# A change to a kernel

A Trainium2 kernel in raw Bass. Each change is traced through the code before it is run; then its result is given, and at the end why.

## The inputs

From the reference program:

~~~python
kernel_name = 'mk_gnn_ffn_d1_gnn_r32_0107b0'
~~~

The reference program's inputs, by name, type and shape:

~~~text
x: float32 [625, 256]
src: int32 [20000]
dst: int32 [20000]
L0_gnn_W0: float32 [512, 256]
L0_gnn_b0: float32 [256]
L0_gnn_W1: float32 [512, 256]
L0_gnn_b1: float32 [256]
L0_gnn_W2: float32 [512, 256]
L0_gnn_b2: float32 [256]
L0_gnn_Wf: float32 [1024, 256]
L0_gnn_bf: float32 [256]
L0_ffn_Wg: float32 [256, 8]
L0_ffn_bg: float32 [8]
L0_ffn_W1: float32 [8, 256, 512]
L0_ffn_b1: float32 [8, 512]
L0_ffn_W2: float32 [8, 512, 256]
L0_ffn_b2: float32 [8, 256]
~~~

## The kernel

This version passes the check below. Parts that the changes do not touch are left out, as marked.

~~~python
import concourse.bass as bass
from concourse import mybir
from contextlib import ExitStack
import numpy as np
NODES = 625
EDGES = 20000
D = 256
LEVELS = 3
EXPERTS = 8
HID = 512
EPS = 1e-5
P = 128
NT = -(-NODES // P)
NPAD = NT * P
LAST = NODES - (NT - 1) * P
KC = D // P
HC = HID // P
EP = 125
ET = EDGES // EP
EH = 2
EQ = ET // EH
assert EP * ET == EDGES and EQ * EH == ET and EQ <= P
CT = 4
CHUNKS = ET // CT
UNROLL = 4
TURNS = CHUNKS // UNROLL
WD = 36
AW = NPAD + WD
MAX_PASSES = -(-NODES // WD)
LOW = 32
BR = LOW + LEVELS + 1
KEY = 1024
assert 2 * CT * EP < 4096
SEGMENTS = [0, 2, 4, 6, 8, TURNS]
assert len(SEGMENTS) == NT + 1
MAX_TILES = (2 * NODES + EXPERTS * (P - 1)) // P
MIN_PAIRS = -(-2 * NODES // (2 * P))
MAX_PAIRS = -(-MAX_TILES // 2)
SLOT_TILES = 2 * (MAX_PAIRS + 2)
SPARE = 2 * NPAD
def build(nc, x, src, dst, W, B, Wf, bf, Wg, bg, W1, b1, W2, b2, out):
    f32, f32r = mybir.dt.float32, mybir.dt.float32r
    bf16, i32, i16, u32 = mybir.dt.bfloat16, mybir.dt.int32, mybir.dt.int16, mybir.dt.uint32
    ALU = mybir.AluOpType
    ACT = mybir.ActivationFunctionType
    AX = mybir.AxisListType
    ds = bass.ds
    y_rows = nc.dram_tensor("y_rows", [SPARE + P, D], f32, kind="Internal").ap()
    ctx = ExitStack()
    with ctx:
        def sb(name, shape, dt, scope=ctx):
            return scope.enter_context(nc.sbuf_tensor(name, shape, dt))
        def sem(name):
            return ctx.enter_context(nc.semaphore(name))
# ... lines 55 to 60 left out
        ident = sb("ident", [P, P], f32)
# ... lines 62 to 72 left out
        gnn = ExitStack()
        w_stage = sb("w_stage", [P, 3, KC, D], f32, gnn)
        w_hi = sb("w_hi", [P, 2, KC, 3 * D], f32r, gnn)
        w_lo = sb("w_lo", [P, 2, KC, 3 * D], f32r, gnn)
        b_rows = sb("b_rows", [BR, D], f32, gnn)
        b_split = sb("b_split", [BR, D], f32r, gnn)
        row_pick = sb("row_pick", [BR, LEVELS + 1, P], f32r, gnn)
        a_f = sb("a_f", [P, NT, AW], f32, gnn)
        a_hi = sb("a_hi", [P, NT, AW], f32r, gnn)
        rdeg = sb("rdeg", [P, NPAD], f32, gnn)
        dg_f = sb("dg_f", [P, NT, P], f32, gnn)
        dg_hi = sb("dg_hi", [P, NT, P], f32r, gnn)
        ht_f = sb("ht_f", [P, KC, NPAD], f32, gnn)
        ht_hi = sb("ht_hi", [P, KC, NPAD], f32r, gnn)
        ht_lo = sb("ht_lo", [P, KC, NPAD], f32r, gnn)
        ys_hi = sb("ys_hi", [P, NT, 2 * D], f32r, gnn)
        ys_lo = sb("ys_lo", [P, NT, 2 * D], f32r, gnn)
        xn = x1_sb
        src_nat = sb("src_nat", [EQ, EH, EP], i32, gnn)
        dst_nat = sb("dst_nat", [EQ, EH, EP], i32, gnn)
        dst_chunk = sb("dst_chunk", [CHUNKS, CT * EP], i32, gnn)
        hi_nat = sb("hi_nat", [EQ, EH, EP], i32, gnn)
        lo_nat = sb("lo_nat", [EQ, EH, EP], i32, gnn)
# ... lines 96 to 172 left out
        bank = [ctx.enter_context(nc.psum_tensor(f"bank{i}", [P, 512], f32)) for i in range(2)]
        cnt_ps = ctx.enter_context(nc.psum_tensor("cnt_ps", [P, 1024], f32))
        bank += [cnt_ps[:, 0:512], cnt_ps[:, 512:1024]]
        bank += [ctx.enter_context(nc.psum_tensor("bank4", [P, 512], f32))]
        g_ps = [ctx.enter_context(nc.psum_tensor(f"g_ps{i}", [P, 512], f32)) for i in range(3)]
        def g_tile(t):
            return g_ps[t // 2][:, (t % 2) * D:(t % 2) * D + D]
# ... lines 180 to 191 left out
        b_ready = sem("b_ready")
# ... lines 193 to 203 left out
        var_ready = sem("var_ready")
        std_ready = sem("std_ready")
        xn_ready = sem("xn_ready")
        xn_t_done = sem("xn_t_done")
        ht_hi_done = sem("ht_hi_done")
        ht_f_done = sem("ht_f_done")
        ht_ready = sem("ht_ready")
        turn_ready = sem("turn_ready")
        hot_chunk = sem("hot_chunk")
        chunk_free = sem("chunk_free")
        chunk_done = sem("chunk_done")
        a_written = sem("a_written")
        meta_ready = sem("meta_ready")
        a_complete = sem("a_complete")
        a_added = sem("a_added")
        a_added_pool = sem("a_added_pool")
        cnt_done = sem("cnt_done")
        dg_done = sem("dg_done")
        ys_done = sem("ys_done")
        ys_hi_done = sem("ys_hi_done")
        ys_ready = sem("ys_ready")
        z_done = sem("z_done")
        g_done = sem("g_done")
        x1_ready = sem("x1_ready")
# ... lines 228 to 256 left out
        out_ready = sem("out_ready")
        out_stored = sem("out_stored")
        block = ctx.enter_context(nc.Block())
        x_rows = x[0:(NT - 1) * P, :].rearrange("(t p) d -> p t d", p=P)
        HALVES = [(0, 3 * P), (3 * P, NPAD)]
        Z_OUT = [(h, c) for h in range(2) for c in range(KC)]
        def ys_bank(l, t):
            return (4, 2, 3)[t % 3] if l == 0 else (4, 0)[t % 2]
        DVE_ADDS = 3
        def gather_ps():
            return bank[0].rearrange("p (k s) -> p k s", k=KC)
        def pairs(eng):
            return eng.value_load(pairs_i[0:1, 0:1], min_val=MIN_PAIRS, max_val=MAX_PAIRS)
        def expert_of(eng, s):
            return eng.value_load(owner_i[0:1, ds(s, 1)], min_val=0, max_val=EXPERTS - 1)
        def pane(c):
            return bank[c % 2][:, 0:NT * WD].rearrange("p (n w) -> p n w", n=NT)
        def pass_end(eng):
            return eng.value_load(meta_i[0:1, 0:1], min_val=2, max_val=MAX_PASSES + 1)
        def general(eng):
            return eng.value_load(meta_i[0:1, 1:2], min_val=0, max_val=1)
        def window_start(eng, c):
            return eng.value_load(base_i[0:1, ds(c, 1)], min_val=0, max_val=NPAD)
        @block.sync
        def _(sp):
# ... lines 282 to 288 left out
            for i, b in enumerate(B + [bf]):
                for row in (i, LOW + i):
                    sp.dma_start(b_rows[row:row + 1, :], b.unsqueeze(0)).then_inc(small_in, 16)
            for l in range(LEVELS + 1):
                if l:
                    sp.wait_ge(w_split, l)
                if l < LEVELS:
                    sp.dma_start(w_stage[:, 0:2, :, :],
                                 W[l].rearrange("(h k p) d -> p h k d", h=2, k=KC)).then_inc(w_in[l], 16)
                sp.dma_start(w_stage[:, 2, :, :],
                             Wf[l * D:(l + 1) * D, :].rearrange("(k p) d -> p k d", k=KC)).then_inc(w_in[l], 16)
            sp.dma_start(wg_sb[:], Wg.rearrange("(k p) e -> p k e", k=KC)).then_inc(ffn_w_in, 16)
            sp.dma_start(bg_row[:], bg.unsqueeze(0)).then_inc(ffn_w_in, 16)
            for e in range(EXPERTS):
                sp.dma_start(w1_sb[:, e, :, :], W1[e].rearrange("(k p) h -> p k h", k=KC)).then_inc(ffn_w_in, 16)
                sp.dma_start(w2_sb[:, e, :, :], W2[e].rearrange("(k p) d -> p k d", k=HC)).then_inc(ffn_w_in, 16)
            sp.wait_ge(x1_ready, NT)
# ... lines 306 to 321 left out
        def _(pool):
            n = [0]
            def chain(ins):
                n[0] += 1
                ins.then_inc(pool_chain, 1)
                pool.wait_ge(pool_chain, n[0])
# ... lines 328 to 332 left out
            pool.iota(iota_lo[:], pattern=[[1, P], [0, CT]], base=0, channel_multiplier=0,
                      allow_small_or_imprecise_dtypes=True).then_inc(consts, 1)
            pool.iota(iota_key[:].rearrange("p (n w) i -> p n w i", n=NT),
                      pattern=[[KEY, NT], [1, WD], [0, CT]], base=0, channel_multiplier=0,
                      allow_small_or_imprecise_dtypes=True).then_inc(consts, 1)
            pool.iota(steps[:], pattern=[[WD, MAX_PASSES]], base=0, channel_multiplier=0,
                      allow_small_or_imprecise_dtypes=True).then_inc(consts, 1)
            pool.memset(ones_rowf[:], 1.0).then_inc(consts, 1)
            pool.memset(ones_sq[:].bitcast(f32), 1.0).then_inc(consts, 1)
            pool.memset(ones_bf[:], 1.0).then_inc(consts, 1)
            chain(pool.memset(tri_bf[:], 0.0))
            pool.affine_select(out=tri_bf[:], in_=tri_bf[:], compare_op=ALU.is_ge, fill=1.0, base=0,
                               pattern=[[-1, P]], channel_multiplier=1).then_inc(consts, 1)
            pool.memset(a_hi[:].bitcast(f32), 0.0).then_inc(a_zeroed, 1)
            pool.memset(a_f[:], 0.0).then_inc(a_zeroed, 1)
            pool.wait_ge(consts, 1)
            pool.tensor_tensor(row_pick[:], ident[0:BR, 0:LEVELS + 1].unsqueeze(2).broadcast_to((BR, LEVELS + 1, P)),
                               ident[0:BR, LOW:LOW + LEVELS + 1].unsqueeze(2).broadcast_to((BR, LEVELS + 1, P)),
                               ALU.add).then_inc(b_ready, 1)
            pool.wait_ge(small_in, 16 * 2 * (LEVELS + 1))
            chain(pool.tensor_copy(b_split[:], b_rows[:]))
            pool.tensor_tensor(b_split[LOW:, :], b_rows[LOW:, :], b_split[LOW:, :].bitcast(f32), ALU.subtract)\
                .then_inc(b_ready, 1)
            pool.wait_ge(b_ready, 2)
            def split_weights(l):
                r = l % 2
                pool.wait_ge(w_in[l], 32 if l < LEVELS else 16)
                if l >= 2:
                    pool.wait_ge(z_done if l - 2 < LEVELS else g_done, 4 * (l - 1))
                parts = [(2, w_stage[:, 2, :, :])]
                if l < LEVELS:
                    chain(pool.tensor_tensor(w_stage[:, 0, :, :], w_stage[:, 0, :, :], w_stage[:, 1, :, :], ALU.subtract))
                    parts = [(0, w_stage[:, 1, :, :]), (1, w_stage[:, 0, :, :]), (2, w_stage[:, 2, :, :])]
                for i, part in parts:
                    pool.tensor_copy(w_hi[:, r, :, i * D:(i + 1) * D], part).then_inc(pool_chain, 1)
                    n[0] += 1
                pool.wait_ge(pool_chain, n[0])
                for i, part in parts:
                    pool.tensor_tensor(w_lo[:, r, :, i * D:(i + 1) * D], part,
                                       w_hi[:, r, :, i * D:(i + 1) * D].bitcast(f32), ALU.subtract)\
                        .then_inc(pool_chain, 1)
                    n[0] += 1
                pool.wait_ge(pool_chain, n[0])
                pool.sem_inc(w_split, 1)
# ... lines 377 to 385 left out
            pool.iota(iota_e[:], pattern=[[0, NT], [1, EXPERTS]], base=0, channel_multiplier=0,
                      allow_small_or_imprecise_dtypes=True).then_inc(ffn_consts, 1)
            pool.iota(node_id[:], pattern=[[P, NT]], base=0, channel_multiplier=1,
                      allow_small_or_imprecise_dtypes=True).then_inc(ffn_consts, 1)
            pool.memset(zeros_e[:], 0.0).then_inc(ffn_consts, 1)
            pool.iota(row_id[:], pattern=[[NPAD, 2], [P, NT]], base=1, channel_multiplier=1,
                      allow_small_or_imprecise_dtypes=True).then_inc(ffn_consts, 1)
            pool.iota(iota_s[:], pattern=[[1, SLOT_TILES]], base=0, channel_multiplier=0,
                      allow_small_or_imprecise_dtypes=True).then_inc(ffn_consts, 1)
            pool.iota(iota_p[:], pattern=[[1, P]], base=0, channel_multiplier=0,
                      allow_small_or_imprecise_dtypes=True).then_inc(ffn_consts, 1)
            pool.iota(spare_row[:], pattern=[[0, 1]], base=SPARE + 1, channel_multiplier=1,
                      allow_small_or_imprecise_dtypes=True).then_inc(ffn_consts, 1)
            pool.sem_inc(y_landed, 2)
            pool.wait_ge(rows_ready, 1)
            n_pairs = pairs(pool)
            with pool.Fori(0, n_pairs) as p:
                pool.tensor_copy(row_now[:], row_of[:, ds(p * 2, 2)]).then_inc(row_taken, 1)
                pool.wait_ge(row_taken, p + 1)
                for h in range(2):
                    pool.wait_ge(y_ready, p * 2 + (h + 2))
                    pool.sem_inc(pool_turn, 1)
                    pool.indirect_dma_start(
                        out=y_rows, out_offset=bass.IndirectOffsetOnAxis(ap=row_now[:, h:h + 1], axis=0),
                        in_=y_sb[:, h, :], in_offset=None).then_inc(y_scattered, 16)
                    pool.wait_ge(y_scattered, (p * 2 + (h + 1)) * 16)
                    pool.sem_inc(y_landed, 1)
            pool.sem_inc(all_scattered, 1)
        @block.scalar
        def _(act):
            act.wait_ge(var_ready, 1)
            act.activation(std[:], var_eps[:], ACT.Sqrt).then_inc(std_ready, 1)
            for i, (h, c) in enumerate(Z_OUT):
                act.wait_ge(xn_t_done, i + 1)
                a, b = HALVES[h]
                act.copy(ht_hi[:, c, a:b], bank[i][:, 0:b - a]).then_inc(ht_hi_done, 1)
            def ys_upper(l, t):
                n = l * NT + t
                act.wait_ge(ys_done, n + 1)
                act.copy(ys_hi[:, t, :], bank[ys_bank(l, t)][:, :]).then_inc(ys_hi_done, 1)
            def write_turn(matrices, turn, g, summed, first):
                for c in range(UNROLL):
                    start = window_start(act, g * UNROLL + c)
                    act.wait_ge(a_written, turn * UNROLL + (c + 2))
                    act.wait_ge(summed, first + (c + 1))
                    act.copy(matrices[c % 2][:, :, ds(start, WD)], pane(c)).then_inc(a_written, 1)
            act.wait_ge(a_zeroed, 2)
            act.wait_ge(base_ready, 1)
# ... lines 434 to 442 left out
                    act.wait_ge(base_ready, v + 1)
                    act.sem_inc(pass_begun, 1)
                    with act.Fori(0, TURNS) as g:
                        write_turn((a_f, a_f), v * TURNS + g, g, chunk_done, ((v - 1) * TURNS + g) * UNROLL)
            act.drain().then_inc(a_complete, 1)
            ys_upper(0, NT - 1)
            for l in range(LEVELS):
                if l:
                    for t in range(NT):
                        ys_upper(l, t)
                for i, (h, c) in enumerate(Z_OUT):
                    act.wait_ge(ht_f_done, 4 * l + i + 1)
                    a, b = HALVES[h]
                    act.copy(ht_hi[:, c, a:b], ht_f[:, c, a:b]).then_inc(ht_hi_done, 1)
            act.wait_ge(var_ready, 2)
            act.activation(std[:], var_eps[:], ACT.Sqrt).then_inc(std_ready, 1)
            act.wait_ge(std_ready, 2)
            act.activation(warm[:], std[:], ACT.Gelu)
            for i in range(NT):
                act.wait_ge(x2_t_ps, i + 1)
                act.copy(x2_t[:, :, i * P:(i + 1) * P],
                         bank[i % 2][:, 0:D].rearrange("p (k s) -> p k s", k=KC)).then_inc(x2_t_ready, 1)
            act.wait_ge(x2_ready, NT)
            act.copy(x2_hi[:], x2[:]).then_inc(x2_hi_done, 1)
            def gathered_x(p):
                act.wait_ge(gathered, p + 1)
                act.copy(xt[:], gather_ps()).then_inc(xt_ready, 1)
            def gelu(s):
                act.wait_ge(pre_ready, s + 1)
                act.activation(h_act[:], h_pre[:], ACT.Gelu).then_inc(act_ready, 1)
            def h_transposed(s):
                act.wait_ge(t_done, s + 1)
                act.copy(h_t[:], bank[2].rearrange("p (k s) -> p k s", k=HC)).then_inc(h_t_ready, 1)
            gathered_x(0)
            gelu(0)
# ... lines 478 to 485 left out
        def _(dve):
            n = [0]
            def chain(ins):
                n[0] += 1
                ins.then_inc(vec, 1)
                dve.wait_ge(vec, n[0])
            def layer_norm_stats(tile_of, round_):
# ... lines 493 to 497 left out
                chain(last)
                dve.tensor_scalar(var_eps[:], mv[:, :, 1], EPS, None, ALU.add).then_inc(var_ready, 1)
                dve.wait_ge(std_ready, round_)
                chain(dve.reciprocal(rstd[:], std[:]))
# ... lines 502 to 521 left out
            cols = bank[0][0:EP, 0:2 * ET].rearrange("p (a t) -> p a t", a=2)
            dve.tensor_copy(edge_rel[:, 0, :], cols[:, 0, :]).then_inc(edge_col_done, 1)
            dve.tensor_copy(edge_key[:], cols[:, 1, :]).then_inc(edge_col_done, 1)
            dve.wait_ge(span_ps, 1)
            chain(dve.tensor_copy(span_bc[:], bank[1][:, 0:2 * CHUNKS].rearrange("p (a c) -> p a c", a=2)))
            def set_windows():
                dve.tensor_tensor(edge_rel[:, 1, :].rearrange("p (c i) -> p c i", i=CT),
                                  edge_key[:].rearrange("p (c i) -> p c i", i=CT),
                                  span_bc[0:EP, 0, :].unsqueeze(2).broadcast_to((EP, CHUNKS, CT)), ALU.subtract)
                dve.tensor_copy(base_i[:], span_bc[0:1, 0, :]).then_inc(base_ready, 1)
# ... lines 532 to 541 left out
            dve.tensor_copy(meta_i[:], meta[:]).then_inc(meta_ready, 1)
            dve.wait_ge(x_in, 32)
            layer_norm_stats(lambda t: x_sb[:, t, :], 1)
            for t in range(NT):
                dve.tensor_scalar(xn[:, t, :], x_sb[:, t, :], mv[:, t, 0:1], rstd[:, t:t + 1],
                                  ALU.subtract, ALU.mult).then_inc(xn_ready, 1)
            def ht_lower(i, upper_of):
                h, c = Z_OUT[i % 4]
                a, b = HALVES[h]
                dve.wait_ge(ht_hi_done, i + 1)
                dve.tensor_tensor(ht_lo[:, c, a:b], upper_of, ht_hi[:, c, a:b].bitcast(f32),
                                  ALU.subtract).then_inc(ht_ready, 1)
            def ys_lower(l, t):
                k = l * NT + t
                dve.wait_ge(ys_hi_done, k + 1)
                dve.tensor_tensor(ys_lo[:, t, :], bank[ys_bank(l, t)][:, :], ys_hi[:, t, :].bitcast(f32),
                                  ALU.subtract).then_inc(ys_ready, 1)
            for i, (h, c) in enumerate(Z_OUT):
                a, b = HALVES[h]
                ht_lower(i, bank[i][:, 0:b - a])
            def hot_turn(turn, g):
                dve.tensor_copy(edge_turn[:], edge_rel[:, :, ds(g * (UNROLL * CT), UNROLL * CT)])\
                    .then_inc(turn_ready, 1)
                dve.wait_ge(turn_ready, turn + 1)
                for c in range(0, UNROLL, 2):
                    dve.wait_ge(chunk_free, turn * UNROLL + (c + 2))
                    pair = edge_turn[:, :, c * CT:(c + 2) * CT].rearrange("p a (c i) -> p a c i", i=CT)
                    dve.tensor_tensor(hot_lo[:, c:c + 2, :, :],
                                      iota_lo[0:EP].unsqueeze(1).broadcast_to((EP, 2, P, CT)),
                                      pair[:, 0].unsqueeze(2).broadcast_to((EP, 2, P, CT)), ALU.is_equal)
                    dve.tensor_tensor(hot_key[:, c:c + 2, :, :],
                                      iota_key[0:EP].unsqueeze(1).broadcast_to((EP, 2, NT * WD, CT)),
                                      pair[:, 1].unsqueeze(2).broadcast_to((EP, 2, NT * WD, CT)), ALU.is_equal)\
                        .then_inc(hot_chunk, 2)
                dve.wait_ge(hot_chunk, turn * UNROLL + UNROLL)
# ... lines 577 to 584 left out
            with dve.If(general(dve) > 0):
                with dve.Fori(1, pass_end(dve)) as v:
                    dve.wait_ge(a_written, v * CHUNKS + 2)
                    dve.sem_inc(pass_begun, 1)
                    with dve.If(v < 2):
                        dve.memset(a_f[:], 0.0).then_inc(a_zeroed, 1)
                        dve.wait_ge(a_zeroed, 3)
                    set_windows()
# ... lines 593 to 596 left out
                    dve.tensor_scalar(span_bc[:, 0, :], span_bc[:, 0, :], float(WD), float(NPAD),
                                      ALU.add, ALU.min).then_inc(window_moved, 1)
                    dve.wait_ge(window_moved, v)
            dve.wait_ge(a_complete, 1)
            for u in range(DVE_ADDS):
                dve.tensor_tensor(a_hi[:, u, :], a_hi[:, u, :].bitcast(f32), a_f[:, u, :], ALU.add).then_inc(a_added, 1)
            for t in (NT - 2, NT - 1):
                ys_lower(0, t)
            dve.wait_ge(cnt_done, 1)
            cnt = cnt_ps[:, 0:NPAD]
            dve.tensor_tensor(dg_f[:], cnt.rearrange("p (t m) -> p t m", t=NT),
                              ident[:].unsqueeze(1).broadcast_to((P, NT, P)), ALU.mult).then_inc(dg_done, 1)
            dve.tensor_scalar(rdeg[:], cnt, 1.0, None, ALU.max).then_inc(dg_done, 1)
            dve.wait_ge(dg_done, 2)
            dve.tensor_copy(dg_hi[:], dg_f[:]).then_inc(dg_done, 1)
            chain(dve.reciprocal(rdeg[:], rdeg[:]))
            for l in range(LEVELS):
                if l:
                    for t in range(NT):
                        ys_lower(l, t)
                for i, (h, c) in enumerate(Z_OUT):
                    a, b = HALVES[h]
                    dve.wait_ge(z_done, 4 * l + i + 1)
                    dve.scalar_tensor_tensor(ht_f[:, c, a:b], bank[i][:, 0:b - a], 0.0, rdeg[:, a:b],
                                             ALU.max, ALU.mult).then_inc(ht_f_done, 1)
                    ht_lower(4 * (l + 1) + i, ht_f[:, c, a:b])
            for t in range(NT):
                dve.wait_ge(g_done, t // 2 + 1)
                dve.tensor_tensor(x1_sb[:, t, :], g_tile(t), x_sb[:, t, :], ALU.add).then_inc(x1_ready, 1)
            dve.wait_ge(x1_ready, NT)
            layer_norm_stats(lambda t: x1_sb[:, t, :], 2)
            for t in range(NT):
                dve.tensor_scalar(x2[:, t, :], x1_sb[:, t, :], mv[:, t, 0:1], rstd[:, t:t + 1],
                                  ALU.subtract, ALU.mult).then_inc(x2_ready, 1)
            dve.wait_ge(ffn_consts, 7)
            chain(dve.tensor_scalar(valid[:], node_id[:], float(NODES), None, ALU.is_lt))
            chain(dve.tensor_tensor(row_id[:], row_id[:], valid[:].unsqueeze(1).broadcast_to((P, 2, NT)), ALU.mult))
            dve.wait_ge(x2_hi_done, 1)
            dve.tensor_tensor(x2_lo[:], x2[:], x2_hi[:].bitcast(f32), ALU.subtract).then_inc(x2_lo_done, 1)
            dve.wait_ge(score_ps, 1)
            chain(dve.tensor_copy(score[:], bank[4][:, 0:NT * EXPERTS].rearrange("p (t e) -> p t e", t=NT)))
# ... lines 638 to 679 left out
            def take_pair(p):
                dve.tensor_copy(pair_pos[:], hot_pos[:, ds(p * 2, 2), :]).then_inc(pair_taken, 1)
            def one_hot(p):
                dve.wait_ge(pair_taken, p + 1)
                for h in range(2):
                    last = dve.tensor_tensor(hot_slot[:, :, h * P:(h + 1) * P],
                                             iota_p[:].unsqueeze(1).broadcast_to((P, NT, P)),
                                             pair_pos[:, h, :].unsqueeze(2).broadcast_to((P, NT, P)), ALU.is_equal)
                last.then_inc(hot_ready, 1)
                dve.wait_ge(hot_ready, p + 1)
            def add_b1(s, e):
                dve.wait_ge(up_done, s + 1)
                dve.wait_ge(act_ready, s)
                dve.tensor_tensor(h_pre[:], bank[1][:, :], b1_bc[:, ds(e, 1), :], ALU.add).then_inc(pre_ready, 1)
            def add_b2(s, h, e):
                dve.wait_ge(y_landed, s + 1)
                dve.wait_ge(down_done, s + 1)
                dve.tensor_tensor(y_sb[:, h, :], bank[3][:, 0:D], b2_bc[:, ds(e, 1), :], ALU.add).then_inc(y_ready, 1)
            dve.tensor_copy(pair_pos[:], hot_pos[:, 0:2, :]).then_inc(pair_taken, 1)
            one_hot(0)
# ... lines 700 to 719 left out
            dve.wait_ge(up_done, 1)
            dve.tensor_tensor(h_pre[:], bank[1][:, :], b1_bc[:, ds(e, 1), :], ALU.add).then_inc(pre_ready, 1)
            dve.wait_ge(row_ps, 1)
            rows_1 = bank[4][:, 0:SLOT_TILES]
            chain(dve.tensor_scalar(unused[:], rows_1, 0.0, spare_row[:], ALU.is_equal, ALU.mult))
            dve.scalar_tensor_tensor(row_of[:], rows_1, -1.0, unused[:], ALU.add, ALU.add).then_inc(rows_ready, 1)
            dve.sem_inc(y_ready, 1)
            with dve.Fori(0, pairs(dve)) as p:
# ... lines 728 to 743 left out
        def _(pe):
            def exact3(out_, lhs, rhs, first, last):
                (lh, ll), (rh, rl) = lhs, rhs
                pe.matmul(out_, lh, rh, start=first, stop=False, skip_group_check=True)
                pe.matmul(out_, lh, rl, start=False, stop=False, skip_group_check=True)
                return pe.matmul(out_, ll, rh, start=False, stop=last, skip_group_check=True)
# ... lines 750 to 758 left out
            pe.matmul(bank[1][:, 0:2 * CHUNKS], ones_sq[0:CHUNKS, :].bitcast(f32),
                      span_diag[:].rearrange("q a c -> q (a c)"), start=True, stop=True).then_inc(span_ps, 1)
            pe.wait_ge(edge_t_done, 1)
            for i, (h, c) in enumerate(Z_OUT):
# ... lines 763 to 765 left out
                if i == 1:
                    pe.wait_ge(base_ready, 1)
                for t in range(a // P, b // P):
                    pe.wait_ge(xn_ready, t + 1)
                    last = pe.transpose(bank[i][:, t * P - a:(t + 1) * P - a], xn[:, t, c * P:(c + 1) * P], ident[:])
                last.then_inc(xn_t_done, 1)
            def ys_product(l, t):
                r, cols, o = l % 2, slice(t * P, (t + 1) * P), bank[ys_bank(l, t)]
                for k in range(KC):
                    exact3(o[:, :], (ht_hi[:, k, cols], ht_lo[:, k, cols]),
                           (w_hi[:, r, k, 0:2 * D], w_lo[:, r, k, 0:2 * D]), k == 0, False)
                pe.matmul(o[:, D:2 * D], row_pick[:, l, :], b_split[:], start=False, stop=True,
                          skip_group_check=True).then_inc(ys_done, 1)
            def g_product(l, t):
                r, cols = l % 2, slice(t * P, (t + 1) * P)
                for k in range(KC):
                    last = exact3(g_tile(t), (ht_hi[:, k, cols], ht_lo[:, k, cols]),
                                  (w_hi[:, r, k, 2 * D:], w_lo[:, r, k, 2 * D:]), False,
                                  l == LEVELS and k == KC - 1)
                return last
            pe.wait_ge(b_ready, 2)
            for t in range(NT):
                pe.matmul(g_tile(t), row_pick[:, LEVELS, :], b_split[:], start=t % 2 == 0, stop=False,
                          skip_group_check=True)
            def sum_turn(turn, g, add_to=None):
                for c in range(UNROLL):
                    if add_to is not None:
# ... lines 793 to 800 left out
                    if add_to is not None:
                        pe.wait_ge(a_written, turn * UNROLL + (c + 2))
                        pe.matmul(pane(c), ident[:], add_to[:, :, ds(start, WD)], start=False, stop=True,
                                  skip_group_check=True).then_inc(chunk_done, 1)
            pe.wait_ge(consts, 8)
            pe.wait_ge(base_ready, 1)
            pe.wait_ge(ht_ready, 4)
            pe.sem_inc(chunk_free, UNROLL)
            for i in range(len(SEGMENTS) - 1):
# ... lines 810 to 813 left out
                if i >= 3:
                    pe.wait_ge(ys_ready, i - 2)
                ys_product(0, i)
            is_general = general(pe)
# ... lines 818 to 823 left out
            pe.wait_ge(a_complete, 1)
            pe.wait_ge(ys_ready, NT)
            parts = [slice(0, 512), slice(512, NPAD)]
            def degrees(ones, a_t):
                for u in range(NT):
                    if u < DVE_ADDS:
                        pe.wait_ge(a_added, u + 1)
                    else:
                        pe.wait_ge(a_added_pool, u - DVE_ADDS + 1)
                    for cols in parts:
                        last = pe.matmul(cnt_ps[:, cols], ones, a_t[:, u, cols], start=u == 0, stop=u == NT - 1,
                                         skip_group_check=True)
                last.then_inc(cnt_done, 1)
            with pe.If(is_general > 0):
                degrees(ones_sq[:].bitcast(f32), a_f)
            with pe.Else():
                degrees(ones_sq[:], a_hi)
            for l in range(LEVELS):
                if l:
                    pe.wait_ge(w_split, l + 1)
                    for t in range(NT):
                        pe.wait_ge(ht_ready, 4 * l + (2 if t < 3 else 4))
                        if t >= 2:
                            pe.wait_ge(ys_ready, l * NT + t - 1)
                        ys_product(l, t)
                for t in range(NT):
                    g_product(l, t)
                def z_sums(y_parts, a_t, dg_t):
                    for i, (h, c) in enumerate(Z_OUT):
                        a, b = HALVES[h]
                        o = bank[i]
                        m = slice(c * P, (c + 1) * P)
                        ms = slice(D + c * P, D + (c + 1) * P)
                        for u in range(NT):
                            if i == 0:
                                pe.wait_ge(ys_ready, l * NT + (u + 1 if l == 0 else max(u + 1, NT - 1)))
                            for y in y_parts:
                                pe.matmul(o[:, 0:b - a], y[:, u, m], a_t[:, u, a:b], start=u == 0 and y is y_parts[0],
                                          stop=False, skip_group_check=True)
                        if l == 0 and i == 0:
                            pe.wait_ge(dg_done, 3)
                        for j in range(a // P, b // P):
                            for y in y_parts:
                                last = pe.matmul(o[:, j * P - a:(j + 1) * P - a], y[:, j, ms], dg_t[:, j, :],
                                                 start=False, stop=j == b // P - 1 and y is y_parts[-1],
                                                 skip_group_check=True)
                        last.then_inc(z_done, 1)
                with pe.If(is_general > 0):
                    z_sums([ys_hi[:].bitcast(f32), ys_lo[:].bitcast(f32)], a_f, dg_f)
                with pe.Else():
                    z_sums([ys_hi, ys_lo], a_hi, dg_hi)
            pe.wait_ge(w_split, LEVELS + 1)
            for t in range(NT):
                pe.wait_ge(ht_ready, 4 * LEVELS + (2 if t < 3 else 4))
                last = g_product(LEVELS, t)
                if t % 2 or t == NT - 1:
                    last.then_inc(g_done, 1)
            for t in range(NT):
                pe.wait_ge(x2_ready, t + 1)
                if t >= 2:
# ... lines 884 to 907 left out
            def gather(p):
                pe.wait_ge(hot_ready, p + 1)
                for k in range(KC):
                    o = bank[0][:, k * 2 * P:(k + 1) * 2 * P]
                    for t in range(NT):
                        pe.matmul(o, x2_hi[:, t, k * P:(k + 1) * P], hot_slot[:, t, :], start=t == 0 and k == 0,
                                  stop=False, skip_group_check=True)
                        last = pe.matmul(o, x2_lo[:, t, k * P:(k + 1) * P], hot_slot[:, t, :], start=False,
                                         stop=t == NT - 1, skip_group_check=True)
                last.then_inc(gathered, 1)
            def up(h, e):
                for k in range(KC):
                    last = pe.matmul(bank[1][:, :], xt[:, k, h * P:(h + 1) * P], w1_sb[:, ds(e, 1), k, :],
                                     start=k == 0, stop=k == KC - 1)
                last.then_inc(up_done, 1)
            def transpose_h(s):
                pe.wait_ge(act_ready, s + 1)
                for k in range(HC):
                    last = pe.transpose(bank[2][:, k * P:(k + 1) * P], h_act[:, k * P:(k + 1) * P], ident[:])
                last.then_inc(t_done, 1)
            def down(s, e):
                pe.wait_ge(y_ready, s + 1)
                pe.wait_ge(h_t_ready, s + 1)
                for k in range(HC):
                    last = pe.matmul(bank[3][:, 0:D], h_t[:, k, :], w2_sb[:, ds(e, 1), k, :], start=k == 0,
                                     stop=k == HC - 1)
                last.then_inc(down_done, 1)
# ... lines 935 to 959 left out
_INS = ["x", "src", "dst"] + [f"L0_gnn_{n}" for n in ("W0", "b0", "W1", "b1", "W2", "b2", "Wf", "bf")] \
    + [f"L0_ffn_{n}" for n in ("Wg", "bg", "W1", "b1", "W2", "b2")]
def kernel(**inputs):
# ... lines 963 to 966 left out
    for name in _INS:
        a = np.ascontiguousarray(inputs[name])
        arrays[f"in_{name}"] = a
        ap[name] = nc.dram_tensor(f"in_{name}", a.shape, mybir.dt.from_np(a.dtype), kind="ExternalInput").ap()
    out = nc.dram_tensor("out_rows", (NODES, D), mybir.dt.float32, kind="ExternalOutput").ap()
# ... lines 972 to 978 left out
~~~

## The check

Each version is built for the chip and then run in the instruction-level simulator with its race detector on. The run must end, and the outputs must be finite and agree with the reference within bounds. A version can fail by a data race, a semaphore race, a deadlock, NaN or inf, wrong values, a read of memory that it has not written, or a refusal by the build. The simulator fills memory that was never written with NaN and refuses most reads of bytes that still belong to an earlier tile. The race detector takes semaphore waits and drains, with what follows from them, as order. Queue order serves between TensorE's matmuls and transposes, except in the row-tile case below; on another engine it does not order a compute instruction's write after an earlier compute instruction's read, whatever the distance. It also counts as data races, when nothing orders them, two engines on one PSUM bank and 32-partition quadrant, reads included; two matmuls from different row tiles of one tiling mode into one bank and quadrant; and two Pool instructions in which different Q7 cores both read or both write the same 16 partitions, the cores being counted from each operand's start partition. A wait on an engine's compute instruction covers its earlier compute instructions. Most reads of SBUF or PSUM bytes last written under another tensor's name are refused, padding included.

## Change 1, to the kernel above

~~~diff
--- before.py
+++ after.py
@@ -80,13 +80,19 @@
         a_f = sb("a_f", [P, NT, AW], f32, gnn)
         a_hi = sb("a_hi", [P, NT, AW], f32r, gnn)
         rdeg = sb("rdeg", [P, NPAD], f32, gnn)
-        dg_f = sb("dg_f", [P, NT, P], f32, gnn)
-        dg_hi = sb("dg_hi", [P, NT, P], f32r, gnn)
+        cnt_f = sb("cnt_f", [P, NPAD], f32, gnn)
+        cnt_r = sb("cnt_r", [BR, NPAD], f32r, gnn)
+        diag = sb("diag", [P, NT, P], f32, gnn)
+        deg_col = sb("deg_col", [P, NT], f32, gnn)
+        rdeg_col = sb("rdeg_col", [P, NT], f32, gnn)
+        b_level = sb("b_level", [BR, LEVELS, D], f32r, gnn)
+        ut_hi = sb("ut_hi", [P, KC, NPAD], f32r, gnn)
+        ut_lo = sb("ut_lo", [P, KC, NPAD], f32r, gnn)
         ht_f = sb("ht_f", [P, KC, NPAD], f32, gnn)
         ht_hi = sb("ht_hi", [P, KC, NPAD], f32r, gnn)
         ht_lo = sb("ht_lo", [P, KC, NPAD], f32r, gnn)
-        ys_hi = sb("ys_hi", [P, NT, 2 * D], f32r, gnn)
-        ys_lo = sb("ys_lo", [P, NT, 2 * D], f32r, gnn)
+        ys_hi = sb("ys_hi", [P, NT, D], f32r, gnn)
+        ys_lo = sb("ys_lo", [P, NT, D], f32r, gnn)
         xn = x1_sb
         src_nat = sb("src_nat", [EQ, EH, EP], i32, gnn)
         dst_nat = sb("dst_nat", [EQ, EH, EP], i32, gnn)
@@ -207,6 +213,8 @@
         xn_t_done = sem("xn_t_done")
         ht_hi_done = sem("ht_hi_done")
         ht_f_done = sem("ht_f_done")
+        h0_copied = sem("h0_copied")
+        g_added = sem("g_added")
         ht_ready = sem("ht_ready")
         turn_ready = sem("turn_ready")
         hot_chunk = sem("hot_chunk")
@@ -218,7 +226,11 @@
         a_added = sem("a_added")
         a_added_pool = sem("a_added_pool")
         cnt_done = sem("cnt_done")
-        dg_done = sem("dg_done")
+        cnt_read = sem("cnt_read")
+        rdeg_ready = sem("rdeg_ready")
+        u0_ready = sem("u0_ready")
+        ut_hi_done = sem("ut_hi_done")
+        ut_ready = sem("ut_ready")
         ys_done = sem("ys_done")
         ys_hi_done = sem("ys_hi_done")
         ys_ready = sem("ys_ready")
@@ -260,8 +272,15 @@
         x_rows = x[0:(NT - 1) * P, :].rearrange("(t p) d -> p t d", p=P)
         HALVES = [(0, 3 * P), (3 * P, NPAD)]
         Z_OUT = [(h, c) for h in range(2) for c in range(KC)]
-        def ys_bank(l, t):
-            return (4, 2, 3)[t % 3] if l == 0 else (4, 0)[t % 2]
+        Z_ORDER = (2, 3, 0, 1)
+        def part(i):
+            (h, c) = Z_OUT[i]
+            return slice(*HALVES[h]), c
+        def z_bank(i):
+            return bank[i][:, 0:HALVES[Z_OUT[i][0]][1] - HALVES[Z_OUT[i][0]][0]]
+        YS_ORDER = (3, 4, 0, 1, 2)
+        def ys_bank(l, j):
+            return bank[(4, 2, 3)[j % 3]][:, 0:D]
         DVE_ADDS = 3
         def gather_ps():
             return bank[0].rearrange("p (k s) -> p k s", k=KC)
@@ -354,6 +373,10 @@
             pool.tensor_tensor(b_split[LOW:, :], b_rows[LOW:, :], b_split[LOW:, :].bitcast(f32), ALU.subtract)\
                 .then_inc(b_ready, 1)
             pool.wait_ge(b_ready, 2)
+            for l in range(LEVELS):
+                pool.tensor_tensor(b_level[:, l, :], b_split[:].bitcast(f32),
+                                   row_pick[:, l, 0:1].bitcast(f32).broadcast_to((BR, D)), ALU.mult).then_inc(b_ready, 1)
+                pool.wait_ge(b_ready, 3 + l)
             def split_weights(l):
                 r = l % 2
                 pool.wait_ge(w_in[l], 32 if l < LEVELS else 16)
@@ -418,11 +441,16 @@
             for i, (h, c) in enumerate(Z_OUT):
                 act.wait_ge(xn_t_done, i + 1)
                 a, b = HALVES[h]
+                act.copy(ht_f[:, c, a:b], bank[i][:, 0:b - a]).then_inc(h0_copied, 1)
                 act.copy(ht_hi[:, c, a:b], bank[i][:, 0:b - a]).then_inc(ht_hi_done, 1)
-            def ys_upper(l, t):
-                n = l * NT + t
-                act.wait_ge(ys_done, n + 1)
-                act.copy(ys_hi[:, t, :], bank[ys_bank(l, t)][:, :]).then_inc(ys_hi_done, 1)
+            def ys_upper(l, j):
+                t = j if l == 0 else YS_ORDER[j]
+                act.wait_ge(ys_done, l * NT + j + 1)
+                if l == 0:
+                    act.copy(ys_hi[:, t, :], ys_bank(l, j)).then_inc(ys_hi_done, 1)
+                else:
+                    act.activation(ys_hi[:, t, :], ys_bank(l, j), ACT.Copy, scale=rdeg_col[:, t:t + 1])\
+                        .then_inc(ys_hi_done, 1)
             def write_turn(matrices, turn, g, summed, first):
                 for c in range(UNROLL):
                     start = window_start(act, g * UNROLL + c)
@@ -446,14 +474,27 @@
                         write_turn((a_f, a_f), v * TURNS + g, g, chunk_done, ((v - 1) * TURNS + g) * UNROLL)
             act.drain().then_inc(a_complete, 1)
             ys_upper(0, NT - 1)
+            act.wait_ge(cnt_read, 1)
+            act.copy(cnt_r[:], cnt_f[0:BR, :]).then_inc(cnt_read, 1)
+            for i in Z_ORDER:
+                cols, c = part(i)
+                act.wait_ge(u0_ready, c + 1)
+                act.copy(ut_hi[:, c, cols], ht_f[:, c, cols]).then_inc(ut_hi_done, 1)
             for l in range(LEVELS):
-                if l:
-                    for t in range(NT):
-                        ys_upper(l, t)
-                for i, (h, c) in enumerate(Z_OUT):
-                    act.wait_ge(ht_f_done, 4 * l + i + 1)
-                    a, b = HALVES[h]
-                    act.copy(ht_hi[:, c, a:b], ht_f[:, c, a:b]).then_inc(ht_hi_done, 1)
+                for j, i in enumerate(Z_ORDER):
+                    cols, c = part(i)
+                    if l == LEVELS - 1:
+                        continue
+                    act.wait_ge(z_done, 4 * l + j + 1)
+                    act.activation(ut_hi[:, c, cols], z_bank(i), ACT.Relu).then_inc(ut_hi_done, 1)
+                if l < LEVELS - 1:
+                    for j in range(NT):
+                        ys_upper(l + 1, j)
+                act.wait_ge(g_added, l + 1)
+                for j, i in enumerate(Z_ORDER):
+                    cols, c = part(i)
+                    act.wait_ge(ht_f_done, 4 * l + j + 1)
+                    act.copy(ht_hi[:, c, cols], ht_f[:, c, cols]).then_inc(ht_hi_done, 1)
             act.wait_ge(var_ready, 2)
             act.activation(std[:], var_eps[:], ACT.Sqrt).then_inc(std_ready, 1)
             act.wait_ge(std_ready, 2)
@@ -545,20 +586,21 @@
             for t in range(NT):
                 dve.tensor_scalar(xn[:, t, :], x_sb[:, t, :], mv[:, t, 0:1], rstd[:, t:t + 1],
                                   ALU.subtract, ALU.mult).then_inc(xn_ready, 1)
-            def ht_lower(i, upper_of):
-                h, c = Z_OUT[i % 4]
-                a, b = HALVES[h]
+            def ys_lower(l, j):
+                t = j if l == 0 else YS_ORDER[j]
+                dve.wait_ge(ys_hi_done, l * NT + j + 1)
+                if l == 0:
+                    dve.tensor_tensor(ys_lo[:, t, :], ys_bank(l, j), ys_hi[:, t, :].bitcast(f32),
+                                      ALU.subtract).then_inc(ys_ready, 1)
+                else:
+                    dve.scalar_tensor_tensor(ys_lo[:, t, :], ys_bank(l, j), rdeg_col[:, t:t + 1],
+                                             ys_hi[:, t, :].bitcast(f32), ALU.mult, ALU.subtract)\
+                        .then_inc(ys_ready, 1)
+            for i in range(4):
+                cols, c = part(i)
                 dve.wait_ge(ht_hi_done, i + 1)
-                dve.tensor_tensor(ht_lo[:, c, a:b], upper_of, ht_hi[:, c, a:b].bitcast(f32),
+                dve.tensor_tensor(ht_lo[:, c, cols], z_bank(i), ht_hi[:, c, cols].bitcast(f32),
                                   ALU.subtract).then_inc(ht_ready, 1)
-            def ys_lower(l, t):
-                k = l * NT + t
-                dve.wait_ge(ys_hi_done, k + 1)
-                dve.tensor_tensor(ys_lo[:, t, :], bank[ys_bank(l, t)][:, :], ys_hi[:, t, :].bitcast(f32),
-                                  ALU.subtract).then_inc(ys_ready, 1)
-            for i, (h, c) in enumerate(Z_OUT):
-                a, b = HALVES[h]
-                ht_lower(i, bank[i][:, 0:b - a])
             def hot_turn(turn, g):
                 dve.tensor_copy(edge_turn[:], edge_rel[:, :, ds(g * (UNROLL * CT), UNROLL * CT)])\
                     .then_inc(turn_ready, 1)
@@ -603,23 +645,47 @@
             for t in (NT - 2, NT - 1):
                 ys_lower(0, t)
             dve.wait_ge(cnt_done, 1)
-            cnt = cnt_ps[:, 0:NPAD]
-            dve.tensor_tensor(dg_f[:], cnt.rearrange("p (t m) -> p t m", t=NT),
-                              ident[:].unsqueeze(1).broadcast_to((P, NT, P)), ALU.mult).then_inc(dg_done, 1)
-            dve.tensor_scalar(rdeg[:], cnt, 1.0, None, ALU.max).then_inc(dg_done, 1)
-            dve.wait_ge(dg_done, 2)
-            dve.tensor_copy(dg_hi[:], dg_f[:]).then_inc(dg_done, 1)
-            chain(dve.reciprocal(rdeg[:], rdeg[:]))
+            dve.tensor_copy(cnt_f[:], cnt_ps[:, 0:NPAD]).then_inc(cnt_read, 1)
+            dve.wait_ge(cnt_read, 1)
+            dve.wait_ge(h0_copied, 4)
+            for c in range(KC):
+                dve.tensor_tensor(ht_f[:, c, :], ht_f[:, c, :], cnt_f[:], ALU.mult).then_inc(u0_ready, 1)
+            for j, i in enumerate(Z_ORDER):
+                cols, c = part(i)
+                dve.wait_ge(ut_hi_done, j + 1)
+                dve.tensor_tensor(ut_lo[:, c, cols], ht_f[:, c, cols], ut_hi[:, c, cols].bitcast(f32),
+                                  ALU.subtract).then_inc(ut_ready, 1)
+            chain(dve.tensor_scalar(rdeg[:], cnt_f[:], 1.0, None, ALU.max))
+            dve.reciprocal(rdeg[:], rdeg[:]).then_inc(rdeg_ready, 1)
+            chain(dve.tensor_tensor(diag[:], cnt_f[:].rearrange("p (t m) -> p t m", t=NT),
+                                    ident[:].unsqueeze(1).broadcast_to((P, NT, P)), ALU.mult))
+            chain(dve.tensor_reduce(deg_col[:], diag[:], AX.X, ALU.add))
+            chain(dve.tensor_scalar(deg_col[:], deg_col[:], 1.0, None, ALU.max))
+            dve.reciprocal(rdeg_col[:], deg_col[:]).then_inc(rdeg_ready, 1)
+            dve.wait_ge(rdeg_ready, 2)
             for l in range(LEVELS):
-                if l:
-                    for t in range(NT):
-                        ys_lower(l, t)
-                for i, (h, c) in enumerate(Z_OUT):
-                    a, b = HALVES[h]
-                    dve.wait_ge(z_done, 4 * l + i + 1)
-                    dve.scalar_tensor_tensor(ht_f[:, c, a:b], bank[i][:, 0:b - a], 0.0, rdeg[:, a:b],
+                if l == 0:
+                    dve.wait_ge(ut_ready, 4)
+                else:
+                    dve.wait_ge(ht_ready, 4 * (l + 1))
+                for j, i in enumerate(Z_ORDER):
+                    cols, c = part(i)
+                    if l < LEVELS - 1:
+                        dve.wait_ge(ut_hi_done, 4 * (l + 1) + j + 1)
+                        dve.scalar_tensor_tensor(ut_lo[:, c, cols], z_bank(i), 0.0, ut_hi[:, c, cols].bitcast(f32),
+                                                 ALU.max, ALU.subtract).then_inc(ut_ready, 1)
+                    else:
+                        dve.wait_ge(z_done, 4 * l + j + 1)
+                    dve.scalar_tensor_tensor(ht_f[:, c, cols], z_bank(i), 0.0, rdeg[:, cols],
                                              ALU.max, ALU.mult).then_inc(ht_f_done, 1)
-                    ht_lower(4 * (l + 1) + i, ht_f[:, c, a:b])
+                if l < LEVELS - 1:
+                    for j in range(NT):
+                        ys_lower(l + 1, j)
+                for j, i in enumerate(Z_ORDER):
+                    cols, c = part(i)
+                    dve.wait_ge(ht_hi_done, 4 * (l + 1) + j + 1)
+                    dve.tensor_tensor(ht_lo[:, c, cols], ht_f[:, c, cols], ht_hi[:, c, cols].bitcast(f32),
+                                      ALU.subtract).then_inc(ht_ready, 1)
             for t in range(NT):
                 dve.wait_ge(g_done, t // 2 + 1)
                 dve.tensor_tensor(x1_sb[:, t, :], g_tile(t), x_sb[:, t, :], ALU.add).then_inc(x1_ready, 1)
@@ -769,13 +835,14 @@
                     pe.wait_ge(xn_ready, t + 1)
                     last = pe.transpose(bank[i][:, t * P - a:(t + 1) * P - a], xn[:, t, c * P:(c + 1) * P], ident[:])
                 last.then_inc(xn_t_done, 1)
-            def ys_product(l, t):
-                r, cols, o = l % 2, slice(t * P, (t + 1) * P), bank[ys_bank(l, t)]
+            def ys_product(l, j):
+                t = j if l == 0 else YS_ORDER[j]
+                r, cols, o = l % 2, slice(t * P, (t + 1) * P), ys_bank(l, j)
+                (hi, lo) = (ht_hi, ht_lo) if l == 0 else (ut_hi, ut_lo)
                 for k in range(KC):
-                    exact3(o[:, :], (ht_hi[:, k, cols], ht_lo[:, k, cols]),
-                           (w_hi[:, r, k, 0:2 * D], w_lo[:, r, k, 0:2 * D]), k == 0, False)
-                pe.matmul(o[:, D:2 * D], row_pick[:, l, :], b_split[:], start=False, stop=True,
-                          skip_group_check=True).then_inc(ys_done, 1)
+                    last = exact3(o, (hi[:, k, cols], lo[:, k, cols]),
+                                  (w_hi[:, r, k, 0:D], w_lo[:, r, k, 0:D]), k == 0, k == KC - 1)
+                last.then_inc(ys_done, 1)
             def g_product(l, t):
                 r, cols = l % 2, slice(t * P, (t + 1) * P)
                 for k in range(KC):
@@ -838,43 +905,74 @@
                 degrees(ones_sq[:].bitcast(f32), a_f)
             with pe.Else():
                 degrees(ones_sq[:], a_hi)
+            def gathered_sum(l, i, y_parts, a_t, first, last):
+                cols, c = part(i)
+                m = slice(c * P, (c + 1) * P)
+                for u in range(NT):
+                    for y in y_parts:
+                        step = pe.matmul(z_bank(i), y[:, u, m], a_t[:, u, cols],
+                                         start=first and u == 0 and y is y_parts[0],
+                                         stop=last and u == NT - 1 and y is y_parts[-1], skip_group_check=True)
+                if last:
+                    step.then_inc(z_done, 1)
+            def own_part(l, i, bias, cnt, first, last):
+                cols, c = part(i)
+                m = slice(c * P, (c + 1) * P)
+                pe.matmul(z_bank(i), bias[:, l, m], cnt[:, cols], start=first, stop=False, skip_group_check=True)
+                for k in range(KC):
+                    step = exact3(z_bank(i), (w_hi[:, l % 2, k, D + c * P:D + (c + 1) * P],
+                                              w_lo[:, l % 2, k, D + c * P:D + (c + 1) * P]),
+                                  (ut_hi[:, k, cols], ut_lo[:, k, cols]), False, last and k == KC - 1)
+                if last and c == KC - 1:
+                    step.then_inc(z_done, KC)
+            def level_sums(l, y_parts, a_t, bias, cnt):
+                if l == 0:
+                    pe.wait_ge(ys_ready, NT)
+                    for i in range(4):
+                        if i == 2:
+                            pe.wait_ge(cnt_read, 2)
+                        gathered_sum(l, i, y_parts, a_t, True, False)
+                    pe.wait_ge(ut_ready, 4)
+                    for i in Z_ORDER:
+                        own_part(l, i, bias, cnt, False, True)
+                else:
+                    pe.wait_ge(ht_f_done, 4 * l)
+                    own_part(l, 0, bias, cnt, True, False)
+                    own_part(l, 1, bias, cnt, True, False)
+                    pe.wait_ge(ys_ready, (l + 1) * NT)
+                    own_part(l, 2, bias, cnt, True, False)
+                    own_part(l, 3, bias, cnt, True, False)
+                    for i in (2, 3):
+                        gathered_sum(l, i, y_parts, a_t, False, True)
+                    pe.wait_ge(ht_ready, 4 * (l + 1))
+                    for t in range(NT):
+                        step = g_product(l, t)
+                    step.then_inc(g_added, 1)
+                    for i in (0, 1):
+                        gathered_sum(l, i, y_parts, a_t, False, True)
+            for t in range(NT):
+                last = g_product(0, t)
+            last.then_inc(g_added, 1)
             for l in range(LEVELS):
                 if l:
                     pe.wait_ge(w_split, l + 1)
-                    for t in range(NT):
-                        pe.wait_ge(ht_ready, 4 * l + (2 if t < 3 else 4))
-                        if t >= 2:
-                            pe.wait_ge(ys_ready, l * NT + t - 1)
-                        ys_product(l, t)
-                for t in range(NT):
-                    g_product(l, t)
-                def z_sums(y_parts, a_t, dg_t):
-                    for i, (h, c) in enumerate(Z_OUT):
-                        a, b = HALVES[h]
-                        o = bank[i]
-                        m = slice(c * P, (c + 1) * P)
-                        ms = slice(D + c * P, D + (c + 1) * P)
-                        for u in range(NT):
-                            if i == 0:
-                                pe.wait_ge(ys_ready, l * NT + (u + 1 if l == 0 else max(u + 1, NT - 1)))
-                            for y in y_parts:
-                                pe.matmul(o[:, 0:b - a], y[:, u, m], a_t[:, u, a:b], start=u == 0 and y is y_parts[0],
-                                          stop=False, skip_group_check=True)
-                        if l == 0 and i == 0:
-                            pe.wait_ge(dg_done, 3)
-                        for j in range(a // P, b // P):
-                            for y in y_parts:
-                                last = pe.matmul(o[:, j * P - a:(j + 1) * P - a], y[:, j, ms], dg_t[:, j, :],
-                                                 start=False, stop=j == b // P - 1 and y is y_parts[-1],
-                                                 skip_group_check=True)
-                        last.then_inc(z_done, 1)
+                    for j in range(NT):
+                        if YS_ORDER[j] >= 3:
+                            pe.wait_ge(ut_ready, 4 * l + 2)
+                            pe.wait_ge(ht_f_done, 4 * (l - 1) + 2)
+                        else:
+                            pe.wait_ge(ut_ready, 4 * l + 4)
+                        if j >= 3:
+                            pe.wait_ge(ys_ready, l * NT + j - 2)
+                        ys_product(l, j)
                 with pe.If(is_general > 0):
-                    z_sums([ys_hi[:].bitcast(f32), ys_lo[:].bitcast(f32)], a_f, dg_f)
+                    level_sums(l, [ys_hi[:].bitcast(f32), ys_lo[:].bitcast(f32)], a_f, b_level[:].bitcast(f32),
+                               cnt_f[0:BR, :])
                 with pe.Else():
-                    z_sums([ys_hi, ys_lo], a_hi, dg_hi)
+                    level_sums(l, [ys_hi, ys_lo], a_hi, b_level, cnt_r)
             pe.wait_ge(w_split, LEVELS + 1)
             for t in range(NT):
-                pe.wait_ge(ht_ready, 4 * LEVELS + (2 if t < 3 else 4))
+                pe.wait_ge(ht_ready, 4 * (LEVELS + 1))
                 last = g_product(LEVELS, t)
                 if t % 2 or t == NT - 1:
                     last.then_inc(g_done, 1)
~~~

### Trace

1. The diff, in order.
- SBUF: `dg_f` and `dg_hi` go. `cnt_f`, `cnt_r`, `diag`, `deg_col`, `rdeg_col`, `b_level`, `ut_hi`, `ut_lo` come. `ys_hi`/`ys_lo` halve to [P, NT, D].
- Semaphores: `dg_done` goes. `h0_copied`, `g_added`, `cnt_read`, `rdeg_ready`, `u0_ready`, `ut_hi_done`, `ut_ready` come.
- Helpers: `Z_ORDER` (2,3,0,1), `part`, `z_bank`, `YS_ORDER` (3,4,0,1,2). `ys_bank` now returns banks 4,2,3,4,2, columns 0:256.
- Pool: three `b_level` products on `b_ready`.
- ACT: extra copy to `ht_f`, scaled `ys_hi`, `cnt_r`, Relu to `ut_hi`, wait on `g_added`.
- DVE: `cnt_f`, u0 products, `ut_lo`, both reciprocals, reordered level loop.
- PE: narrower `ys_product`, `own_part`, `gathered_sum`, `level_sums`, moved `g_product`, final wait 16.

2. Space. Added: 3·2560 + 40 + 3072 + 10240 = 21032 bytes. Removed: 5120 + 10240 = 15360. In summed tensor sizes the growth is 5672 bytes per partition; the total cannot be formed because lines 96 to 172 are left out.

3. Algebra. Old: z = A·(hW0) + deg·(hW1 + b). New level 0: u = cnt·h, and `own_part` adds W1ᵀu plus `b_level`×`cnt`. For l ≥ 1, h = relu(z)/max(deg,1), so deg·h = relu(z) where deg ≥ 1. At deg 0 the gathered column, u and the bias term are all 0, so z = 0 and both forms agree. `ys` is (uW0)·`rdeg_col`, which equals hW0. `rdeg_col` needs cnt at node t·128+p; the identity mask in `diag` keeps exactly m = p. The weight slices D+c·P match the old `ms`. The values agree.

4. Bias. `row_pick[:, l, 0:1]` is 1 in rows l and 32+l, so `b_level` keeps the upper and lower halves of b_l. Does PE read `b_level` too early, as it waits only `b_ready` 2? Pool waits `b_ready` 3, 4, 5 before `split_weights(0)`, whose `w_split` follows a completion wait. Level 0's wait on `w_split` is in unprinted lines, but the printed PE wait `ys_ready` NT cannot help alone. DVE/ACT supply no edge; the weights used by `ys_product(0, …)` need that same `w_split`. Levels 1 and 2 wait 2 and 3 in print. The count of 2 on `b_ready` still comes only from the first two increments, since Pool waits for them first.

5. Level 0 counts. DVE copies `cnt_ps` to `cnt_f` after `cnt_done`, `cnt_read` = 1. ACT waits 1, writes `cnt_r` (36 partitions), 2. PE waits 2 before banks 2 and 3 are overwritten and before any `own_part`. Banks 0 and 1, written meanwhile, are free: `a_complete` follows ACT's pane copies. The two increments are ordered, so no ambiguous wait.

6. u0. ACT's four `ht_f` copies give `h0_copied` 4, DVE waits 4, multiplies in place. ACT waits `u0_ready` c+1 for c = 0,1,0,1, and DVE's `ut_lo` waits `ut_hi_done` 1..4, which carries its own product's completion. `ht_f` is next overwritten after `ut_ready` 4, closing write-after-read on DVE. ACT's early double read of bank i ends before `ht_hi_done`, on which DVE waits, so no shared-bank read remains.

7. `z_done`. Level 0: `own_part(2)` increments nothing, (3) adds 2, (0) nothing, (1) adds 2: total 4. Could ACT overwrite `ut_hi[:, 0, 384:640]` while `own_part(3)` reads it? The wait for 1 is met only at 2, after (3). First-half columns are similarly held until 4. Level 1 has all own parts ahead of the gathered sums, which give 5,6,7,8. Level 2 gives 9 to 12, matching DVE's `4 * l + j + 1`. Pool's weight waits of 4 and 8 mean levels 0 and 1 are complete; `g_product(1)` precedes the increment to 8. TensorE matmuls complete in program order, as the Trainium skill's TensorE page states.

8. `ut` counts. `ut_hi_done`: 4, 8, 12. `ut_ready`: 4, 8, 12. PE at l=1 waits 6 for t=3,4 and 8 for the rest; l=2 waits 10 and 12. Z_ORDER puts second-half columns first, matching tiles 3 and 4.

9. Banks at l=1. j=0 uses bank 4, drained under `ys_ready` 5. j=1 uses bank 2, j=2 bank 3: `ht_f_done` 2 says DVE finished both, and ACT's Relu reads finished before that through `ut_hi_done`. j=3 reuses bank 4 after `ys_ready` 6; j=4 reuses bank 2 after 7. `own_part` 0,1 wait `ht_f_done` 4; 2,3 wait `ys_ready` 10. At l=2 the numbers are 6, 11, 12, 8, 15. The PSUM page's rule is per bank and quadrant; DVE reads bank i only after ACT's read of it, and ACT has moved to another bank.

10. `rdeg_col` on ACT. Its read follows `ys_done` 6, after `ut_ready` 6, after DVE's wait `rdeg_ready` 2. Ordered. The scale is a [P,1] operand, a form the ScalarE page allows; Copy with such a scale is a builder question. The `tensor_reduce` argument order is likewise not shown elsewhere in print.

11. `ht` reuse. ACT waits `g_added` l+1 before writing `ht_hi`: 1 after `g_product(0)`, 2 and 3 inside levels 1 and 2. `ht_ready` runs 4, 8, 12, 16; PE waits 8, 12, then 16. Overwriting `ht_f` at l=1 waits `ht_ready` 8, which implies ACT's reads ended.

12. Is there a cycle? At l=1 PE issues all `ys_product`, ACT and DVE drain them, PE does own parts and gathered 2,3, then waits `ht_ready` 8. DVE needs `ht_hi_done` 8, ACT needs `g_added` 1, already given. Meanwhile level 1's z 5,6 wait in place. No cycle; level 2 needs `g_added` 2, sent before `z_done` 7.

13. `ys_hi` rewritten at level l+1 waits `ys_done`, behind all gathered reads. If and Else branches carry equal waits and increments. `part` inside `split_weights` is local there.

14. No fault follows from the printed lines. The riskiest new access is ACT's overwrite of `ut_hi` after level 0, closed by the late `step.then_inc(z_done, KC)`. Residual doubt lies in space, in shifted scoped tensors, and in operand acceptance. The forecast is a pass.

Verdict before the run: it passes the check (chance of passing: 79 in 100).

### Result

The version passed the check.

## Why change 1 passed

A near version failed with a data race:

~~~text
RaceCondition: Single-core race (core 0)
WRITE(ut_hi) without proper synchronization with prior op READ(ut_hi) which is PE instruction #301, but this WRITE is only synchronized with PE instructions through #297.
Prior Instruction I-2461 :  PE Matmult out=[dt.float32@cnt_ps_set+512:[[1024, 128], [1, 256]]] in=[dt.float32r@ut_hi_set+384:[[1280, 128], [1, 256]], dt.float32r@w_lo_set+384:[[3072, 128], [1, 128]]] start_tensor_calc=False stop_tensor_calc=False tile_size=(128, 128) tile_position=(0, 0) 
[cut]
~~~

From that version to this one:

~~~diff
--- before.py
+++ after.py
@@ -215,4 +215,5 @@
         ht_f_done = sem("ht_f_done")
         h0_copied = sem("h0_copied")
+        g_added = sem("g_added")
         ht_ready = sem("ht_ready")
         turn_ready = sem("turn_ready")
@@ -490,4 +491,5 @@
                     for j in range(NT):
                         ys_upper(l + 1, j)
+                act.wait_ge(g_added, l + 1)
                 for j, i in enumerate(Z_ORDER):
                     cols, c = part(i)
@@ -663,4 +665,8 @@
             dve.wait_ge(rdeg_ready, 2)
             for l in range(LEVELS):
+                if l == 0:
+                    dve.wait_ge(ut_ready, 4)
+                else:
+                    dve.wait_ge(ht_ready, 4 * (l + 1))
                 for j, i in enumerate(Z_ORDER):
                     cols, c = part(i)
@@ -918,6 +924,6 @@
                                               w_lo[:, l % 2, k, D + c * P:D + (c + 1) * P]),
                                   (ut_hi[:, k, cols], ut_lo[:, k, cols]), False, last and k == KC - 1)
-                if last:
-                    step.then_inc(z_done, 1)
+                if last and c == KC - 1:
+                    step.then_inc(z_done, KC)
             def level_sums(l, y_parts, a_t, bias, cnt):
                 if l == 0:
@@ -935,14 +941,17 @@
                     own_part(l, 1, bias, cnt, True, False)
                     pe.wait_ge(ys_ready, (l + 1) * NT)
+                    own_part(l, 2, bias, cnt, True, False)
+                    own_part(l, 3, bias, cnt, True, False)
                     for i in (2, 3):
-                        own_part(l, i, bias, cnt, True, False)
                         gathered_sum(l, i, y_parts, a_t, False, True)
                     pe.wait_ge(ht_ready, 4 * (l + 1))
                     for t in range(NT):
-                        g_product(l, t)
+                        step = g_product(l, t)
+                    step.then_inc(g_added, 1)
                     for i in (0, 1):
                         gathered_sum(l, i, y_parts, a_t, False, True)
             for t in range(NT):
-                g_product(0, t)
+                last = g_product(0, t)
+            last.then_inc(g_added, 1)
             for l in range(LEVELS):
                 if l:
~~~

The riskiest place is ACT's `act.activation(ut_hi[:, c, cols], z_bank(i), ACT.Relu)`. It writes only panel c. Yet `own_part` for either value of c reads both k panels of `ut_hi` in those columns.

In the near version `if last: step.then_inc(z_done, 1)` fired after `own_part(2)`. ACT could then write `ut_hi[:, 0, 384:640]` while `own_part(3)` was still reading it.

The message names that read. Output `cnt_ps_set+512` is `bank[3]`, `ut_hi_set+384` is k = 0 at columns 384:640, and `w_lo_set+384` is r = 0, k = 0, D + 128. Level 1 has r = 1, and no Relu write to `ut_hi` follows level 2's products, so this is level 0. The write's exact instruction is not printed; the Relu for i = 2 is likely.

Now `if last and c == KC - 1: step.then_inc(z_done, KC)` withholds both counts until the second product of each half ends. At levels 1 and 2 the own parts of 2 and 3 both precede `gathered_sum(l, 2, ...)`, which signals. Level 1 had the same exposure in the near version; its separate failure was not run.

The deciding rule is the checker's, shown in the message: a compute instruction's write must be synchronized past every earlier read of the bytes by another engine's compute instructions. TensorE's in-order completion, from the Trainium skill's TensorE page, lets one late increment cover both products.

On a chip. No chip run of this version is shown, and a pass in the simulator leaves that open.

The trace in hindsight. The forecast was right. Step 7 decided it: it asked whether ACT could overwrite `ut_hi[:, 0, 384:640]` under `own_part(3)` and closed this with the delayed increment of 2, then noted that level 1 puts the own parts first. Recounted, level 0 gives 2 and 4, level 1 gives 5 to 8, level 2 gives 9 to 12. Step 2 could not form the SBUF total, and step 4 left level 0's `w_split` wait to unprinted lines. The pass settles both for the build and the checker, along with step 10's doubts on Copy with a [P, 1] scale and on the `tensor_reduce` arguments.

To carry over. When a matmul result is written back over its own operand buffer, check that the semaphore releasing the write fires after every product that reads those bytes, including products for other output blocks that share the contraction panels.
